# A change to a kernel

A Trainium2 kernel in raw Bass. Each change is traced through the code before it is run; then its result is given, and at the end why.

## The inputs

From the reference program:

~~~python
kernel_name = 'mk_metaformer_d1_conv_nchw384_r4_c982e1'
~~~

The reference program's inputs, by name, type and shape:

~~~text
x: float32 [4, 96, 56, 56]
L0_conv_w_v: float32 [96, 1, 3, 3]
L0_conv_b_v: float32 [96]
L0_conv_w_q: float32 [96, 1, 3, 3]
L0_conv_b_q: float32 [96]
L0_conv_w_k: float32 [96, 1, 3, 3]
L0_conv_b_k: float32 [96]
L0_conv_w_off1: float32 [96, 1, 3, 3]
L0_conv_b_off1: float32 [96]
L0_conv_ln_g: float32 [96]
L0_conv_ln_b: float32 [96]
L0_conv_w_off2: float32 [2, 96]
L0_conv_w_out: float32 [96, 96]
L0_ffn_gate_w: float32 [96, 4]
L0_ffn_gate_b: float32 [4]
L0_ffn_w1: float32 [4, 96, 384]
L0_ffn_b1: float32 [4, 384]
L0_ffn_w2: float32 [4, 384, 96]
L0_ffn_b2: float32 [4, 96]
~~~

## The kernel

This version passes the check below. Parts that the changes do not touch are left out, as marked.

~~~python
import concourse.bass as bass
from concourse import mybir
from contextlib import ExitStack
BATCH, C, H, W = 4, 96, 56, 56
PIX = H * W
HK, WK = H // 2, W // 2
SAMPLES = HK * WK
HEADS, HC = 12, 32
CH_PER_HEAD = C // HEADS
QUARTERS = HC // CH_PER_HEAD
QPIX = PIX // QUARTERS
SCALE = HC ** -0.5
EXPERTS, HID = 4, 4 * C
LN1_EPS, OFF_EPS, LN2_EPS = 1e-6, 1e-5, 1e-5
TP = 112
NT = PIX // TP
GRP = 4
NG = NT // GRP
GPIX = GRP * TP
SP = 98
NS = SAMPLES // SP
YPIX = QPIX // 2
NY = PIX // YPIX
HCH = 128
XC = C + EXPERTS
NCH = EXPERTS * HID // HCH
CPE = HID // HCH
TAPS = 9
OFF, KEY, VALUE, QUERY = range(4)
BLOCKS, CB = 3, 32
QT = NT // QUARTERS
QH = H // QUARTERS
QSAMP = SAMPLES // QUARTERS
# ... lines 34 to 40 left out
def jobs(b, name, number):
    return [(b, name, g) for g in range(number)]
def act_jobs():
    order = jobs(0, "xT", NG) + jobs(0, "pad", 2 * BLOCKS) + jobs(0, "offT", 2) + jobs(0, "offc", 2)
# ... lines 45 to 60 stand in the diff
    return order
def dve_jobs():
    order = jobs(0, "offs", 1)
    for b in range(BATCH):
        order += jobs(b, "kv", QUARTERS) + jobs(b, "y", NY) + jobs(b, "x1c", NG)
        if b + 1 < BATCH:
            order += jobs(b + 1, "offs", 1)
    return order
ACT_AT = {job: i for i, job in enumerate(act_jobs())}
DVE_AT = {job: i for i, job in enumerate(dve_jobs())}
CHUNKS = NG * NCH
OUTPUTS = NG * EXPERTS
FREE_OUTPUTS = EXPERTS
NORM_DVE = 4
GATHER_AFTER = 2
# ... lines 76 to 89 stand in the diff
        self.spread = {name: spread for name, _, spread, _ in stages}
        self.dve_us = {name: us for name, _, _, us in stages if us}
        ends = [0] + [start + spread for _, start, spread, _ in stages]
        assert all(end <= start for end, start in zip(ends, self.start.values())) and ends[-1] <= CHUNKS
    def at(self, name, g=0):
        return self.start[name] + self.spread[name] * g // (NG - 1)
    def last(self, name):
        return self.start[name] + self.spread[name]
    def needed(self, name):
        return max(0, (self.start[name] + self.spread[name] - 2) // CPE - 1)
    def outputs(self, name):
        made = max(0, (self.start[name] - 1) // CPE)
        number = max(self.needed(name), int((self.start[name] - 1) / CPE - OUTPUT_LAG), 0)
        assert number <= made
        return number
FIRST_PLAN, PLAN, LAST_PLAN = Plan(FIRST_ROUND), Plan(ROUND), Plan(LAST_ROUND)
for plan in (PLAN, LAST_PLAN):
    assert EXPERTS * (GATHER_AFTER + 1) <= plan.outputs("kv")
    assert plan.outputs("valT") < EXPERTS * (GATHER_AFTER + 2)
def build(nc, t, out):
# ... lines 110 to 113 left out
    with ExitStack() as ctx:
# ... lines 115 to 130 left out
        ident_gate = sb("ident_gate", [C, XC])
# ... lines 132 to 137 left out
        xT = sb("xT", [TP, BLOCKS * (2 * (QUARTERS + 1) + (QT - 2) * QUARTERS) * CB])
        valT = sb("valT", [TP, QUARTERS, QT, C])
# ... lines 140 to 145 left out
        x1T = big[0:TP, 0:NT * XC].rearrange("p (t c) -> p t c", c=XC)
        key_area = sb("key_area", [128, NS * C])
        key = key_area[:, 0:BLOCKS * QSAMP].rearrange("c (i p) -> c i p", i=BLOCKS)
        vs = key_area[0:SP, :].rearrange("p (n c) -> p n c", n=NS)
        keyT = sb("keyT", [SP, NS, C])
        kv_area = sb("kv_area", [128, QUARTERS * QUARTERS * C])
        kv = kv_area[0:C, :].rearrange("d (q i k c) -> d q i k c", q=QUARTERS, i=BLOCKS, k=QUARTERS)
        off = kv_area[:, 0:BLOCKS * QSAMP].rearrange("c (i p) -> c i p", i=BLOCKS)
        offT = kv_area[0:SP, BLOCKS * QSAMP:BLOCKS * QSAMP + NS * C].rearrange("p (n c) -> p n c", n=NS)
        mix_area = sb("mix_area", [128, QUARTERS * BLOCKS * C])
        mix = mix_area[:, :].rearrange("c (q i o) -> c q i o", q=QUARTERS, i=BLOCKS)
        offg = mix_area[0:C, 0:SAMPLES]
        st = sb("st", [128, NT, 6])
# ... lines 159 to 182 left out
        gateT = sb("gateT", [NT * EXPERTS, TP])
# ... lines 184 to 199 left out
        def tiles_of(s):
            if s == 0:
                return first_tiles[:, :, 0:QUARTERS, :]
            if s == QT - 1:
                return last_tiles[:, :, 1:, :]
            return inner_tiles[:, s - 1, :, :, :]
# ... lines 206 to 213 left out
        py = [pb(f"py{i}", [128, 512]) for i in range(2)]
# ... lines 215 to 224 left out
        act_full = sem("act_full")
        act_done = sem("act_done")
        dve_full = sem("dve_full")
        dve_done = sem("dve_done")
        dve_step = sem("dve_step")
        x_stats = sem("x_stats")
# ... lines 231 to 233 left out
        off_conv = sem("off_conv")
        key_conv = sem("key_conv")
        val_conv = sem("val_conv")
        query_conv = sem("query_conv")
# ... lines 238 to 246 left out
        x1_stats = sem("x1_stats")
# ... lines 248 to 257 left out
        gate_centred = sem("gate_centred")
# ... lines 259 to 271 left out
        def first(b):
            return b == 0
# ... lines 274 to 279 left out
        def acted(b, name, g=0):
            return act_job(b, name, g)[1]
        def dved(b, name, g=0):
            return dve_job(b, name, g)[1]
# ... lines 284 to 290 left out
        def x_of(b):
            return xbuf[b % 3][0:C, :]
        def gate_rows(b):
            return gates[b * NG:(b + 1) * NG, :].rearrange("g (r p) -> (g r) p", p=TP)
        def wait(eng, semaphore, value):
            if not (isinstance(value, int) and value <= 0):
                eng.wait_ge(semaphore, value)
# ... lines 298 to 345 left out
        def _(pe):
            def act_bank(b, name, g=0):
                i, done = act_job(b, name, g)
                wait(pe, act_done, done - 2)
                return pa[i]
# ... lines 351 to 354 left out
            def transposes(bank, ins, size, n):
                for k, piece in enumerate(ins):
                    last = nc.tensor.transpose(bank[0:n, k * size:(k + 1) * size], piece, ident[0:size, 0:size])
                return last
            def x_to_tokens(b, before=lambda g: None):
                pe.wait_ge(centred, 1)
                if not first(b):
                    pe.wait_ge(x_in[b], 16)
                for s in range(QT):
                    before(s)
                    if first(b):
                        for n, (start, end) in enumerate(X_PARTS):
                            if s == start:
                                pe.wait_ge(x_part[n], 16)
                    bank = act_bank(b, "xT", s)
                    for j in range(QUARTERS):
                        t0 = (j * QT + s) * TP
                        last = nc.tensor.matmul(bank[0:TP, j * C:(j + 1) * C], x_of(b)[:, t0:t0 + TP], ident_gate[:, 0:C], start=True, stop=True)
                    last.then_inc(act_full, 1)
            def halo(bank, at, pieces, rows):
                return nc.tensor.matmul(bank[:, at:at + W], pieces, ident[0:TP, rows * W:(rows + 1) * W], start=True, stop=True)
            def quarters_back(b, before=lambda g: None):
                for g in range(2 * BLOCKS):
# ... lines 378 to 391 left out
                    else:
                        halo(bank, 0, stationary(last_tiles[:, :, 0:QUARTERS, :], i), 1)
                        for k in range(TOP_TILES):
                            last = nc.tensor.transpose(bank[:, W + k * TP:W + (k + 1) * TP], stationary(tiles_of(k), i), ident[0:TP, 0:TP])
                        last.then_inc(act_full, 1)
            def to_samples(b, name, src, ready, count):
                pe.wait_ge(ready, count)
                for h in range(2):
                    bank = act_bank(b, name, h)
                    for i in range(BLOCKS):
                        last = nc.tensor.transpose(bank[0:SP, i * 128:(i + 1) * 128], src[:, i, h * SP:(h + 1) * SP], ident[:, :])
                    last.then_inc(act_full, 1)
            def convolve(number):
                for n in range(convolved[0], convolved[0] + number):
                    m, i, h = first_convs[n]
                    if n >= 2:
                        pe.wait_ge(conv_done, n - 1)
                    bank = ph[n % 2][:, 0:YPIX].rearrange("c (h w) -> c h w", w=W)
                    for k in range(TAPS):
                        dy, dx = k // 3 + h * (QH // 2), k % 3
                        last = nc.tensor.matmul(bank, diag_of[(m, i)][:, k, :], xpad[:, i, dy:dy + QH // 2, dx:dx + W], start=(k == 0), stop=(k == TAPS - 1))
                    last.then_inc(conv_full, 1)
                convolved[0] += number
            convolved = [0]
            def off_to_channels(b):
                pe.wait_ge(off_normed, b + 1)
                for g in range(2):
                    bank = act_bank(b, "offc", g)
                    transposes(bank, [offT[:, 4 * g + k, :] for k in range(4)], SP, C).then_inc(act_full, 1)
            def offsets(b):
                if first(b):
                    pe.wait_ge(consts_in, NCONST)
                pe.wait_ge(act_done, acted(b, "offc", 1))
                bank = dve_bank(b, "offs")
                for k in range(NS):
                    last = nc.tensor.matmul(bank[0:SP, 2 * k:2 * k + 2], offg[:, k * SP:(k + 1) * SP], woff2[:, :], start=True, stop=True)
                last.then_inc(dve_full, 1)
            def head(b):
                pe.wait_ge(tiles_zero, 1)
                x_to_tokens(b)
# ... lines 432 to 442 stand in the diff
                nc.tensor.matmul(py[0][0:C, 0:EXPERTS], mean_of, gate_w[:, :], start=True, stop=True).then_inc(gate_mean, 1)
            def rest(b, with_head, plan, chunks_to):
                chunks_to(plan.at("valT"))
                pe.wait_ge(val_conv, b + 1)
                if first(b):
                    pe.wait_ge(conv_done, VALUE_CONVS)
                for s in range(QT):
                    chunks_to(plan.at("valT", s))
                    bank = act_bank(b, "valT", s)
# ... lines 452 to 465 stand in the diff
                keyq = keyT[:, :, :].rearrange("p (q h) c -> p h q c", h=2)
                for q in range(QUARTERS):
                    pe.wait_ge(sampled, b * QUARTERS + q + 1)
                    bank = dve_bank(b, "kv", q)
                    for h in range(2):
                        last = nc.tensor.matmul(bank[0:C, 0:QUARTERS * C], vs[:, 2 * q + h, :], keyq[:, h], start=(h == 0), stop=(h == 1))
                    last.then_inc(dve_full, 1)
                for q in range(QUARTERS):
                    pe.wait_ge(dve_done, dved(b, "kv", q))
                    bank = act_bank(b, "mix", q)
                    for i in range(BLOCKS):
                        last = nc.tensor.matmul(bank[:, i * C:(i + 1) * C], kv[:, q, i, :, :].rearrange("d k c -> d (k c)"), wout[:, :], start=True, stop=True)
                    last.then_inc(act_full, 1)
                chunks_to(plan.at("y"))
# ... lines 480 to 486 stand in the diff
                    for i in range(BLOCKS):
# ... lines 488 to 509 stand in the diff
                    if g < NORM_DVE:
                        pe.wait_ge(x1_normed, b * 2 + g // 2 + 1)
                    else:
                        pe.wait_ge(x1_normed_act, b * (NG - NORM_DVE) + g - NORM_DVE + 1)
                    bank = dve_bank(b, "x1c", g)
                    transposes(bank, [x1T[:, GRP * g + k, 0:C] for k in range(GRP)], TP, C).then_inc(dve_full, 1)
                chunks_to(plan.at("gateT"))
                pe.wait_ge(gate_ready, b + 1)
                bank = act_bank(b, "gateT")
                transposes(bank, [gate[:, :, :, :].rearrange("p g e s -> p (g e s)")], TP, NT * EXPERTS).then_inc(act_full, 1)
                if with_head:
                    chunks_to(plan.at("offc"))
# ... lines 522 to 524 left out
            def experts(b):
                issued = [0]
                def second(k):
# ... lines 528 to 532 left out
                    nc.tensor.matmul(py[e % 2][0:C, 0:GPIX], w2[:, c, :], hid[:, k % 3, :], start=(j == 0), stop=(j == CPE - 1)).then_inc(hid_used, 1)
                def issue_to(end):
                    while issued[0] < end:
                        k = issued[0]
                        g, c = k // NCH, k % NCH
                        if c == 0:
                            pe.wait_ge(dve_done, dved(b, "x1c", g))
# ... lines 540 to 597 left out
        def _(act):
            def empty(b, name, g, dst, n, size, scale=1.0):
                i, full = act_job(b, name, g)
                act.wait_ge(act_full, full)
                src = pa[i][0:n, 0:size]
                if len(dst.shape) == 3:
                    src = src.rearrange("p (a c) -> p a c", a=dst.shape[1])
                nc.scalar.activation(dst, src, ACT.Copy, scale=scale).then_inc(act_done, 1)
            def scale(b, tiles):
                for n, tile in tiles:
                    last = nc.scalar.activation(tile, tile, ACT.Copy, scale=rstd[0:TP, n:n + 1])
                return last
            def x_to_tokens(b, before=lambda g: None):
                for s in range(QT):
                    before(s)
                    bank, full = act_job(b, "xT", s)
                    act.wait_ge(act_full, full)
                    nc.scalar.activation(tiles_of(s).rearrange("p i j c -> p j i c"),
                                         pa[bank][0:TP, 0:QUARTERS * C].rearrange("p (j i c) -> p j i c", j=QUARTERS, i=BLOCKS), ACT.Copy).then_inc(act_done, 1)
            def padded(b, before=lambda g: None):
                act.wait_ge(x_stats, b + 1)
                for s in reversed(range(TOP_TILES + 1, QT)):
                    scale(b, [(s * QUARTERS + j, tiles_of(s)[:, :, j, :]) for j in range(QUARTERS)]).then_inc(x_normed_act, 1)
                for g in range(2 * BLOCKS):
                    before(g)
                    i, low = g % BLOCKS, g // BLOCKS
                    bank, full = act_job(b, "pad", g)
                    act.wait_ge(act_full, full)
                    size, r = (LOW_PIX, 1 + 2 * TOP_TILES) if low else (TOP_PIX, 0)
                    nc.scalar.activation(xpad[:, i, r:r + size // W, 1:1 + W], pa[bank][:, 0:size].rearrange("c (h w) -> c h w", w=W), ACT.Copy).then_inc(act_done, 1)
            def samples(b, name, dst, size):
                for h in range(2):
                    bank, full = act_job(b, name, h)
                    act.wait_ge(act_full, full)
                    nc.scalar.activation(dst[:, h:NS:2, :].rearrange("p j (i c) -> p i j c", i=BLOCKS),
                                         pa[bank][0:SP, 0:BLOCKS * 128].rearrange("p (i j c) -> p i j c", i=BLOCKS, c=CB), ACT.Copy, scale=size).then_inc(act_done, 1)
            def off_to_samples(b):
                samples(b, "offT", offT, 1.0)
            def key_to_samples(b):
                samples(b, "keyT", keyT, SCALE)
            def off_gelu(b):
                for g in range(2):
                    i, full = act_job(b, "offc", g)
                    act.wait_ge(act_full, full)
                    nc.scalar.activation(offg[:, g * 4 * SP:(g + 1) * 4 * SP], pa[i][0:C, 0:4 * SP], ACT.Gelu, bias=ln_gb[:, 1:2], scale=ln_gb[:, 0:1]).then_inc(act_done, 1)
# ... lines 643 to 645 left out
            def convolved(start, end):
                for n in range(start, end):
                    m, i, h = first_convs[n]
                    dst = {VALUE: val, QUERY: query}[m][:, i, h * YPIX:(h + 1) * YPIX]
                    act.wait_ge(conv_full, n + 1)
                    nc.scalar.activation(dst, ph[n % 2][:, 0:YPIX], ACT.Identity, bias=conv_b[:, m, i:i + 1]).then_inc(conv_done, 1)
            def head(b):
                x_to_tokens(b)
# ... lines 654 to 665 stand in the diff
                for s in range(QT):
                    gelus_to(plan.at("valT", s))
                    bank, full = act_job(b, "valT", s)
                    act.wait_ge(act_full, full)
                    nc.scalar.activation(valT[:, :, s, :].rearrange("p j (i c) -> p i j c", i=BLOCKS),
                                         pa[bank][0:TP, 0:BLOCKS * 128].rearrange("p (i j c) -> p i j c", i=BLOCKS, c=CB), ACT.Copy).then_inc(act_done, 1)
                act.wait_ge(act_done, acted(b, "valT", QT - 1))
# ... lines 673 to 702 stand in the diff
                    i, full = dve_job(b, "x1c", g)
                    act.wait_ge(dve_full, full)
                    nc.scalar.activation(xh(b, g), pd[i][0:C, 0:GPIX], ACT.Copy).then_inc(x_high, 1)
                act.wait_ge(x1_stats, b + 1)
                for g in range(NG):
                    if NORM_DVE + g < NG:
                        scale(b, [(n, x1T[:, n, 0:C]) for n in range((NORM_DVE + g) * GRP, (NORM_DVE + g + 1) * GRP)]).then_inc(x1_normed_act, 1)
                    channels(g)
                gelus_to(plan.at("exp"))
                act.wait_ge(score_ready, b + 1)
                nc.scalar.activation(ex[:, :, :], sc[:, :, :], ACT.Exp).then_inc(score_exp, 1)
                gelus_to(plan.at("gateT"))
                empty(b, "gateT", 0, gateT[:, :], NT * EXPERTS, TP)
                act.wait_ge(act_done, acted(b, "gateT"))
                act.dma_start(gate_rows(b), gateT[:, :]).then_inc(gate_out, 16)
# ... lines 718 to 722 left out
            def experts(b):
                done = [0]
                def gelus_to(end):
                    while done[0] < end:
                        k = done[0]
                        act.wait_ge(hid_full, b * CHUNKS + k + 1)
                        nc.scalar.activation(hid[:, k % 3, :], ph[k % 2][:, 0:GPIX], ACT.Gelu, bias=b1[:, k % NCH:k % NCH + 1]).then_inc(hid_act, 1)
                        done[0] += 1
                return gelus_to
            def last_experts(b):
                for k in range(CHUNKS):
                    act.wait_ge(hid_full, b * CHUNKS + k + 1)
                    for dst, ready in ((hid_hi, hid_hi_ready), (hid, hid_act)):
                        nc.scalar.activation(dst[:, k % 3, :], ph[k % 2][:, 0:GPIX], ACT.Gelu, bias=b1[:, k % NCH:k % NCH + 1]).then_inc(ready, 1)
# ... lines 737 to 740 left out
            gelus_to = experts(0)
            rest(0, True, FIRST_PLAN, gelus_to)
            for b in range(1, BATCH - 1):
                rest(b, True, PLAN, gelus_to)
                gelus_to(CHUNKS)
                gelus_to = experts(b)
# ... lines 747 to 750 left out
        def _(dve):
# ... lines 752 to 761 left out
            v.tensor_scalar(ident_gate[:, 0:C], ident[0:C, 0:C], -1.0 / C, None, ALU.add).then_inc(centred, 1)
# ... lines 763 to 768 left out
            def statistics(np_, nt, eps, with_mean, turn):
# ... lines 770 to 778 left out
                link(v.tensor_scalar(A(sv), A(sv), 1.0 / C, eps, ALU.mult, ALU.add))
# ... lines 780 to 782 left out
                for n in range(3):
                    link(v.scalar_tensor_tensor(A(su), A(sv), -0.5, A(rstd), ALU.mult, ALU.mult))
                    link(v.tensor_tensor(A(su), A(su), A(rstd), ALU.mult))
                    ins = v.scalar_tensor_tensor(A(rstd), A(su), 1.5, A(rstd), ALU.add, ALU.mult)
                    if n < 2:
# ... lines 788 to 805 stand in the diff
                    ins = v.tensor_tensor(part, part, by[:, s, :, :, :].to_broadcast([TP, BLOCKS, QUARTERS, CB]), ALU.mult)
# ... lines 807 to 814 stand in the diff
                                    rstd[0:TP, tiles].rearrange("p (t o) -> p t o", o=1).to_broadcast([TP, 2 * GRP, C]), ALU.mult).then_inc(x1_normed, 1)
                turn(2.0)
            def tap(m, k, dst, stride, ready, blocks):
                dy, dx = k // 3, k % 3
                for i in blocks:
                    src = xpad[:, i, dy:dy + QH:stride, dx:dx + W:stride]
                    to = dst[:, i, :].rearrange("c (h w) -> c h w", w=W // stride)
                    w = conv_w[:, m, i, k:k + 1]
                    if k == 0:
                        tapped[(m, i)] = step(v.tensor_scalar(to, src, w, conv_b[:, m, i:i + 1], ALU.mult, ALU.add))
                        continue
                    need(tapped[(m, i)])
                    ins = v.scalar_tensor_tensor(to, src, w, to, ALU.mult, ALU.add)
                    if k < TAPS - 1:
                        tapped[(m, i)] = step(ins)
# ... lines 830 to 840 stand in the diff
                link(v.scalar_tensor_tensor(big, src, m, dst, ALU.mult, ALU.is_lt))
                link(v.tensor_tensor(dst, dst, big, ALU.subtract))
            def normalise_off(b, turn):
                for g in range(2):
                    dve.wait_ge(act_done, acted(b, "offT", g))
                    for k in range(g, NS, 2):
                        last = v.bn_stats(st[0:SP, k, :], offT[:, k, :])
                link(last)
                link(statistics(SP, NS, OFF_EPS, True, turn))
                turn(3.0)
                for k in range(NS):
                    last = v.tensor_scalar(offT[:, k, :], offT[:, k, :], mean[0:SP, k:k + 1], rstd[0:SP, k:k + 1], ALU.subtract, ALU.mult)
                last.then_inc(off_normed, 1)
            def raw_positions(b, turn):
                turn(0.0, "offc")
                turn(0.0, "offs")
                dve.wait_ge(dve_full, dved(b, "offs"))
                v.tensor_tensor(pz[:, :, :], pd[dve_job(b, "offs")[0]][0:SP, 0:2 * NS].rearrange("p (n k) -> p n k", k=2), ref[:, :, :], ALU.add).then_inc(dve_done, 1)
                dve.wait_ge(dve_done, dved(b, "offs"))
                turn(0.2, "tanh")
                v.tensor_copy(gt[:, :, :], pz[:, :, :]).then_inc(pos_raw, 1)
            def positions(b):
# ... lines 863 to 874 left out
                for r, a in enumerate((wi, wf)):
                    for c, d in enumerate((wi, wf)):
                        last = v.tensor_tensor(w4[:, :, r, c], a[:, :, 0], d[:, :, 1], ALU.mult)
                link(last)
            def value_tap(b, k):
                tap(VALUE, k, val, 1, val_conv, dve_blocks(b))
            def query_tap(b, k):
                tap(QUERY, k, query, 1, query_conv, dve_blocks(b))
            def head(b):
                norm_x(b, no_turn)
# ... lines 885 to 896 stand in the diff
                raw_positions(b, no_turn)
# ... lines 898 to 923 stand in the diff
                                w = w4[:, k, r, c:c + 1]
                                if r == c == 0:
                                    dve.wait_ge(gathered[k], (b + 1) * 32)
                                    counts[k] = step(v.tensor_scalar(vs[:, k, :], got[:, k, r, c, :], w, None, ALU.mult))
# ... lines 928 to 934 left out
                for q in range(QUARTERS):
                    dve.wait_ge(dve_full, dved(b, "kv", q))
                    v.tensor_tensor(kv[:, q, :, :, :].rearrange("d i k c -> d k i c"), pd[dve_job(b, "kv", q)[0]][0:C, 0:QUARTERS * C].rearrange("d (k i c) -> d k i c", k=QUARTERS, i=BLOCKS),
                                    head_mask[:, :].rearrange("d (o i c) -> d o i c", o=1, i=BLOCKS).to_broadcast([C, QUARTERS, BLOCKS, CB]), ALU.mult).then_inc(dve_done, 1)
                turn(0.0, "y")
# ... lines 940 to 960 stand in the diff
                link(v.tensor_reduce(mx[:, :], sc[:, :, :], AX.X, ALU.max))
                v.tensor_tensor(sc[:, :, :], sc[:, :, :], full(mx), ALU.subtract).then_inc(score_ready, 1)
                for g in range(NG):
                    dve.wait_ge(x_high, b * NG + g + 1)
                    v.tensor_tensor(xl(b, g), pd[dve_job(b, "x1c", g)[0]][0:C, 0:GPIX], xh(b, g).bitcast(f32), ALU.subtract).then_inc(dve_done, 1)
                    turn(0.7)
                if with_head:
                    dve.wait_ge(x1_normed_act, (b + 1) * (NG - NORM_DVE))
                    normalise_off(b + 1, turn)
                turn(5.0)
                for e in range(EXPERTS):
                    last = v.memset(rank[:, :, e], float(e))
                link(last)
# ... lines 974 to 987 left out
                v.tensor_tensor(gate[:, :, :, :].rearrange("p g e s -> p g s e"), ex[:, :, :].rearrange("p (g s) e -> p g s e", s=GRP),
                                mx[:, :].rearrange("p (g s o) -> p g s o", s=GRP, o=1).to_broadcast([TP, NG, GRP, EXPERTS]), ALU.mult).then_inc(gate_ready, 1)
# ... lines 990 to 999 left out
            def experts(b):
                done = [0]
                def outputs_to(end):
                    while done[0] < end:
                        g, e = done[0] // EXPERTS, done[0] % EXPERTS
                        dve.wait_ge(hid_used, b * CHUNKS + (done[0] + 1) * CPE)
                        if e % 2 == 0:
                            dve.wait_ge(gate_in[e // 2], 16 * (b * NG + g + 1))
                        dve.wait_ge(ye_summed, b * OUTPUTS + done[0] + 1)
                        v.scalar_tensor_tensor(ye[0:C, e, :], py[e % 2][0:C, 0:GPIX], b2[:, e:e + 1], gate_all[0:C, e, :], ALU.add, ALU.mult).then_inc(ye_ready, 1)
                        done[0] += 1
                return outputs_to
            def beside(plan, outputs_to):
                stages = list(plan.dve_us)
                at, spent = [0], [0.0]
                def turn(us, name=None):
                    spent[0] += us
                    if at[0] < len(stages):
                        this = stages[at[0]]
                        before = plan.outputs(stages[at[0] - 1]) if at[0] else 0
                        late = 0 if at[0] else GATES_US
                        part = min(1.0, max(0.0, spent[0] - late) / max(plan.dve_us[this] - late, 1.0))
                        outputs_to(round(before + (plan.outputs(this) - before) * part))
                    if name and name not in plan.dve_us:
                        outputs_to(plan.needed(name))
                    elif name:
                        assert this == name, (this, name)
                        outputs_to(plan.outputs(name))
                        at[0] += 1
                        spent[0] = 0.0
                return turn
# ... lines 1031 to 1034 left out
            def last_experts(b):
                outputs_to = experts(b)
                for k in range(CHUNKS):
                    dve.wait_ge(hid_act, b * CHUNKS + k + 1)
                    wait(dve, hid_used, b * CHUNKS + k - 1)
                    v.tensor_tensor(hid_lo[:, k % 2, :], hid[:, k % 3, :], hid_hi[:, k % 3, :].bitcast(f32), ALU.subtract).then_inc(hid_lo_ready, 1)
                    if k >= CPE + 1 and (k - 1) % CPE == 0:
                        outputs_to((k - 1) // CPE)
                outputs_to(OUTPUTS)
            def no_turn(us, name=None):
                pass
            head(0)
            rest(0, True, no_turn)
            for b in range(1, BATCH - 1):
                outputs_to = experts(b - 1)
                rest(b, True, beside(PLAN, outputs_to))
                outputs_to(OUTPUTS)
            outputs_to = experts(BATCH - 2)
            rest(BATCH - 1, False, beside(LAST_PLAN, outputs_to))
            outputs_to(OUTPUTS)
            last_experts(BATCH - 1)
        @blk.gpsimd
        def _(pool):
# ... lines 1058 to 1076 left out
            for m, i in ((VALUE, 0), (VALUE, 1), (QUERY, 0), (QUERY, 1)):
                p.tensor_tensor(diag_of[(m, i)], ident[:, :].rearrange("c (o d) -> c o d", o=1).to_broadcast([128, TAPS, 128]),
                                conv_w[:, m, i, :].rearrange("c (k o) -> c k o", o=1).to_broadcast([128, TAPS, 128]), ALU.mult).then_inc(diag_ready, 1)
# ... lines 1080 to 1122 left out
~~~

## The check

Each version is built for the chip and then run in the instruction-level simulator with its race detector on. The run must end, and the outputs must be finite and agree with the reference within bounds. A version can fail by a data race, a semaphore race, a deadlock, NaN or inf, wrong values, a read of memory that it has not written, or a refusal by the build. The simulator fills memory that was never written with NaN and refuses most reads of bytes that still belong to an earlier tile.

## Change 1, to the kernel above

~~~diff
--- before.py
+++ after.py
@@ -45,16 +45,14 @@
     for b in range(BATCH):
         more = b + 1 < BATCH
         order += jobs(b, "valT", QT)
-        if b == 0:
-            order += jobs(0, "keyT", 2)
         if more:
-            order += jobs(b + 1, "xT", NG) + jobs(b + 1, "pad", 2 * BLOCKS)
-        order += jobs(b, "mix", QUARTERS)
+            order += jobs(b + 1, "xT", NG)
+        order += jobs(b, "keyT", 2)
+        if more:
+            order += jobs(b + 1, "pad", 2 * BLOCKS)
+        order += jobs(b, "mix", QUARTERS) + jobs(b, "x1T", NG)
         if more:
             order += jobs(b + 1, "offT", 2)
-        order += jobs(b, "x1T", NG)
-        if more:
-            order += jobs(b + 1, "keyT", 2)
         order += jobs(b, "gateT", 1)
         if more:
             order += jobs(b + 1, "offc", 2)
@@ -76,14 +74,14 @@
 QUERY_AHEAD = 2
 VALUE_AHEAD = 2
 GATES_US = 4
-FIRST_ROUND = [("valT", 0, 0, 0), ("xT", 0, 0, 0), ("pad", 0, 0, 0), ("kv", 0, 0, 0), ("y", 0, 0, 0), ("offT", 0, 0, 0), ("x1T", 0, 0, 0),
-               ("keyT", 0, 0, 0), ("x1c", 0, 0, 0), ("exp", 0, 0, 0), ("gateT", 4, 0, 0), ("offc", 5, 0, 0), ("offs", 6, 0, 0), ("tanh", 6, 0, 0), ("end", 6, 0, 0)]
-ROUND = [("valT", 28, 2, 19), ("xT", 37, 2, 0), ("pad", 47, 2, 25), ("kv", 54, 0, 0.5), ("y", 57, 0, 9),
-         ("offT", 58, 0, 19), ("x1T", 60, 2, 0.5), ("keyT", 62, 0, 1), ("x1c", 66, 3, 10), ("exp", 71, 0, 0), ("gateT", 77, 0, 14), ("offc", 79, 0, 0),
+FIRST_ROUND = [("valT", 0, 0, 0), ("xT", 0, 0, 0), ("keyT", 0, 0, 0), ("pad", 0, 0, 0), ("kv", 0, 0, 0), ("y", 0, 0, 0), ("offT", 0, 0, 0),
+               ("x1c", 0, 0, 0), ("exp", 0, 0, 0), ("gateT", 4, 0, 0), ("offc", 5, 0, 0), ("offs", 6, 0, 0), ("tanh", 6, 0, 0), ("end", 6, 0, 0)]
+ROUND = [("valT", 28, 2, 19), ("xT", 32, 2, 0), ("keyT", 38, 0, 0), ("pad", 48, 3, 0), ("kv", 54, 0, 42), ("y", 57, 2, 3), ("offT", 61, 0, 0),
+         ("x1c", 64, 3, 24), ("exp", 70, 0, 0), ("gateT", 76, 0, 18), ("offc", 78, 0, 0),
          ("offs", 82, 0, 0), ("tanh", 83, 0, 5), ("end", 84, 0, 4)]
 OUTPUT_LAG = 1
-LAST_ROUND = [("valT", 26, 2, 19), ("kv", 58, 0, 27), ("y", 58, 0, 9), ("x1T", 60, 2, 16),
-              ("x1c", 66, 3, 8), ("exp", 71, 0, 0), ("gateT", 78, 0, 12), ("end", 84, 0, 1)]
+LAST_ROUND = [("valT", 26, 2, 19), ("keyT", 36, 0, 0), ("kv", 54, 0, 33), ("y", 56, 2, 3),
+              ("x1c", 64, 3, 16), ("exp", 70, 0, 0), ("gateT", 76, 0, 10), ("end", 84, 0, 1)]
 class Plan:
     def __init__(self, stages):
         self.start = {name: start for name, start, _, _ in stages}
@@ -432,11 +430,10 @@
                 quarters_back(b)
                 pe.wait_ge(act_done, acted(b, "pad", 2 * BLOCKS - 1))
                 pe.wait_ge(diag_ready, 2)
-                convolve(2)
+                convolve(3)
                 to_samples(b, "offT", off, off_conv, 1)
                 convolve(1)
                 off_to_channels(b)
-                convolve(1)
                 offsets(b)
                 pe.wait_ge(mean_filled, 1)
                 pe.wait_ge(consts_in, NCONST)
@@ -452,14 +449,17 @@
                     for i in range(BLOCKS):
                         last = nc.tensor.transpose(bank[0:TP, i * 128:(i + 1) * 128], val[:, i, s::QT], ident[:, :])
                     last.then_inc(act_full, 1)
+                if with_head:
+                    chunks_to(plan.at("xT"))
+                    x_to_tokens(b + 1, lambda g: chunks_to(plan.at("xT", g)))
                 if first(b):
                     pe.wait_ge(diag_ready, 4)
                     convolve(2)
-                    to_samples(b, "keyT", key, key_conv, 1)
+                chunks_to(plan.at("keyT"))
+                to_samples(b, "keyT", key, key_conv, b + 1)
+                if first(b):
                     convolve(2)
                 if with_head:
-                    chunks_to(plan.at("xT"))
-                    x_to_tokens(b + 1, lambda g: chunks_to(plan.at("xT", g)))
                     chunks_to(plan.at("pad"))
                     quarters_back(b + 1, lambda g: chunks_to(plan.at("pad", g)))
                 chunks_to(plan.at("kv"))
@@ -480,7 +480,16 @@
                 pe.wait_ge(query_conv, b + 1)
                 if first(b):
                     pe.wait_ge(conv_done, len(first_convs))
+                if first(b):
+                    pe.wait_ge(gate_centred, 1)
+                def x1_to_tokens(g):
+                    pe.wait_ge(dve_done, dved(b, "y", g + 1))
+                    bank = act_bank(b, "x1T", g)
+                    for k in range(GRP):
+                        last = nc.tensor.matmul(bank[0:TP, k * XC:(k + 1) * XC], x_of(b)[:, (GRP * g + k) * TP:(GRP * g + k + 1) * TP], ident_gate[:, :], start=True, stop=True)
+                    last.then_inc(act_full, 1)
                 for n in range(NY):
+                    chunks_to(plan.at("y", min(n, NG - 1)))
                     q, h = n // 2, n % 2
                     pe.wait_ge(act_done, acted(b, "mix", q))
                     bank = dve_bank(b, "y", n)
@@ -488,22 +497,12 @@
                         last = nc.tensor.matmul(bank[0:C, 0:YPIX], mix[:, q, i, :], query[:, i, h * YPIX:(h + 1) * YPIX],
                                                 start=(i == 0), stop=(i == BLOCKS - 1))
                     last.then_inc(dve_full, 1)
+                    if n >= 2:
+                        x1_to_tokens(n - 2)
+                x1_to_tokens(NG - 1)
                 if with_head:
                     chunks_to(plan.at("offT"))
                     to_samples(b + 1, "offT", off, off_conv, b + 2)
-                chunks_to(plan.at("x1T"))
-                if first(b):
-                    pe.wait_ge(gate_centred, 1)
-                for g in range(NG):
-                    chunks_to(plan.at("x1T", g))
-                    pe.wait_ge(dve_done, dved(b, "y", min(NY - 1, ((g + 1) * GPIX - 1) // YPIX)))
-                    bank = act_bank(b, "x1T", g)
-                    for k in range(GRP):
-                        last = nc.tensor.matmul(bank[0:TP, k * XC:(k + 1) * XC], x_of(b)[:, (GRP * g + k) * TP:(GRP * g + k + 1) * TP], ident_gate[:, :], start=True, stop=True)
-                    last.then_inc(act_full, 1)
-                if with_head:
-                    chunks_to(plan.at("keyT"))
-                    to_samples(b + 1, "keyT", key, key_conv, b + 2)
                 chunks_to(plan.at("x1c"))
                 for g in range(NG):
                     chunks_to(plan.at("x1c", g))
@@ -654,12 +653,11 @@
                 act.wait_ge(pad_zero, 1)
                 padded(b)
                 act.wait_ge(conv_in, 32)
-                convolved(0, 2)
+                convolved(0, 3)
                 off_to_samples(b)
-                convolved(2, 3)
+                convolved(3, 4)
                 act.wait_ge(consts_in, NCONST)
                 off_gelu(b)
-                convolved(3, 4)
                 limit_positions(b)
             def rest(b, with_head, plan, gelus_to):
                 gelus_to(plan.at("valT"))
@@ -673,30 +671,30 @@
                 for start in (0, ODD_BASE * 2 * C - C):
                     act.dma_start(flat[start:start + PIX * C].rearrange("(j p k) -> p j k", j=QUARTERS, p=TP),
                                   valT[:, :, :, :].rearrange("p j s c -> p j (s c)")).then_inc(table_out, 16)
+                if with_head:
+                    gelus_to(plan.at("xT"))
+                    x_to_tokens(b + 1, lambda g: gelus_to(plan.at("xT", g)))
                 if first(b):
                     act.wait_ge(weights_split, 1)
                     convolved(4, 6)
-                    key_to_samples(b)
+                gelus_to(plan.at("keyT"))
+                key_to_samples(b)
+                if first(b):
                     convolved(6, 8)
                 if with_head:
-                    gelus_to(plan.at("xT"))
-                    x_to_tokens(b + 1, lambda g: gelus_to(plan.at("xT", g)))
                     gelus_to(plan.at("pad"))
                     padded(b + 1, lambda g: gelus_to(plan.at("pad", g)))
                 gelus_to(plan.at("kv"))
                 for q in range(QUARTERS):
                     empty(b, "mix", q, mix[:, q, :, :], 128, BLOCKS * C)
+                gelus_to(plan.at("y"))
+                act.wait_ge(dve_done, dved(b, "kv", QUARTERS - 1))
+                for g in range(NG):
+                    gelus_to(plan.at("y", g))
+                    empty(b, "x1T", g, x1T[:, GRP * g:GRP * (g + 1), :], TP, GRP * XC)
                 if with_head:
                     gelus_to(plan.at("offT"))
                     off_to_samples(b + 1)
-                gelus_to(plan.at("x1T"))
-                act.wait_ge(dve_done, dved(b, "kv", QUARTERS - 1))
-                for g in range(NG):
-                    gelus_to(plan.at("x1T", g))
-                    empty(b, "x1T", g, x1T[:, GRP * g:GRP * (g + 1), :], TP, GRP * XC)
-                if with_head:
-                    gelus_to(plan.at("keyT"))
-                    key_to_samples(b + 1)
                 gelus_to(plan.at("x1c"))
                 def channels(g):
                     gelus_to(plan.at("x1c", g))
@@ -788,18 +786,21 @@
                         link(ins)
                 turn(1.9)
                 return ins
-            def norm_tokens(b, tile, name, back, eps, stats, turn):
-                for g in range(NG):
-                    dve.wait_ge(act_done, acted(b, name, g))
-                    for k in range(GRP * g, GRP * (g + 1)):
-                        last = v.bn_stats(st[0:TP, k, :], tile(k))
-                    turn(0.7)
+            def bn(b, g, tile, name):
+                dve.wait_ge(act_done, acted(b, name, g))
+                for k in range(GRP * g, GRP * (g + 1)):
+                    last = v.bn_stats(st[0:TP, k, :], tile(k))
+                return last
+            def norm_tokens(b, last, back, eps, stats, turn):
                 link(last)
                 statistics(TP, NT, eps, False, turn).then_inc(stats, 1)
                 dve.wait_ge(stats, b + 1)
                 turn(0.0, back)
             def norm_x(b, turn):
-                norm_tokens(b, lambda n: tiles_of(n // QUARTERS)[:, :, n % QUARTERS, :], "xT", "pad", LN1_EPS, x_stats, turn)
+                for g in range(NG):
+                    last = bn(b, g, lambda n: tiles_of(n // QUARTERS)[:, :, n % QUARTERS, :], "xT")
+                    turn(0.7)
+                norm_tokens(b, last, "pad", LN1_EPS, x_stats, turn)
                 by = rstd[0:TP, :].rearrange("p (s o j u) -> p s o j u", j=QUARTERS, o=1, u=1)
                 for s in range(TOP_TILES + 1):
                     part = tiles_of(s)
@@ -807,8 +808,8 @@
                     if s >= TOP_TILES - 1:
                         ins.then_inc(x_normed, 1)
                 turn(2.0)
-            def norm_x1(b, turn):
-                norm_tokens(b, lambda n: x1T[:, n, 0:C], "x1T", "x1c", LN2_EPS, x1_stats, turn)
+            def norm_x1(b, last, turn):
+                norm_tokens(b, last, "x1c", LN2_EPS, x1_stats, turn)
                 for g in range(0, NORM_DVE, 2):
                     tiles = slice(GRP * g, GRP * (g + 2))
                     v.tensor_tensor(x1T[:, tiles, 0:C], x1T[:, tiles, 0:C],
@@ -830,11 +831,10 @@
                     elif i == blocks[-1]:
                         ins.then_inc(ready, 1)
             tapped = {}
-            def off_key_tap(k):
-                if k < TAPS:
-                    tap(OFF, k, off, 2, off_conv, range(BLOCKS))
-                else:
-                    tap(KEY, k - TAPS, key, 2, key_conv, range(BLOCKS))
+            def off_tap(k):
+                tap(OFF, k, off, 2, off_conv, range(BLOCKS))
+            def key_tap(k):
+                tap(KEY, k, key, 2, key_conv, range(BLOCKS))
             def floor(dst, src, big, m=1.0):
                 link(v.tensor_scalar(dst, src, m, 8388608.0, ALU.mult, ALU.add))
                 link(v.tensor_scalar(dst, dst, 8388608.0, None, ALU.subtract))
@@ -885,12 +885,10 @@
                 dve.wait_ge(conv_in, 32)
                 dve.wait_ge(act_done, acted(b, "pad", 2 * BLOCKS - 1))
                 for k in range(TAPS):
-                    off_key_tap(k)
-                for k in range(4):
+                    off_tap(k)
+                for k in range(TAPS):
                     value_tap(b, k)
                 normalise_off(b, no_turn)
-                for k in range(4, TAPS):
-                    value_tap(b, k)
                 dve.wait_ge(consts_in, NCONST)
                 link(v.tensor_copy(w1_hi[:, :], w1))
                 v.tensor_tensor(w1_lo[:, :], w1, w1_hi[:, :].bitcast(f32), ALU.subtract).then_inc(weights_split, 1)
@@ -898,26 +896,28 @@
                 dve.wait_ge(gate_mean, 1)
                 v.tensor_tensor(ident_gate[:, C:XC], gate_w[:, :], py[0][0:C, 0:EXPERTS], ALU.subtract).then_inc(gate_centred, 1)
                 positions(b)
-                for k in range(TAPS):
-                    off_key_tap(TAPS + k)
             def rest(b, with_head, turn):
                 for k in range(TAPS if first(b) else VALUE_AHEAD, TAPS):
                     turn(2.7, "valT" if k == TAPS - 1 else None)
                     value_tap(b, k)
                     if k == VALUE_AHEAD:
                         positions(b)
+                for k in range(TAPS):
+                    turn(0.9)
+                    key_tap(k)
+                turn(0.0, "keyT")
+                if with_head:
+                    turn(0.0, "xT")
+                    norm_x(b + 1, turn)
                 for k in range(0 if first(b) else QUERY_AHEAD, TAPS):
                     turn(2.7)
                     query_tap(b, k)
                 if first(b):
                     split_w2()
-                if with_head:
-                    turn(0.0, "xT")
-                    norm_x(b + 1, turn)
                 turn(6.0, "kv")
                 counts = {}
-                for half in range(2):
-                    tiles = range(half * NS // 2, (half + 1) * NS // 2)
+                for q in range(QUARTERS):
+                    tiles = range(2 * q, 2 * q + 2)
                     for r in range(2):
                         for c in range(2):
                             for k in tiles:
@@ -940,21 +940,24 @@
                 if with_head:
                     dve.wait_ge(act_done, acted(b + 1, "pad", 2 * BLOCKS - 1))
                     dve.wait_ge(act_full, acted(b, "mix", QUARTERS - 1))
+                tokens1 = lambda n: x1T[:, n, 0:C]
                 for m in range(NY):
                     if with_head:
-                        off_key_tap(2 * m)
-                        off_key_tap(2 * m + 1)
+                        off_tap(m)
                     dve.wait_ge(dve_full, dved(b, "y", m))
                     px = slice(m * YPIX, (m + 1) * YPIX)
                     v.tensor_tensor(x_of(b)[:, px], pd[dve_job(b, "y", m)[0]][0:C, 0:YPIX], x_of(b)[:, px], ALU.add).then_inc(dve_done, 1)
-                if with_head:
-                    off_key_tap(2 * NY)
-                    off_key_tap(2 * NY + 1)
+                    turn(1.4)
+                    if m >= 3:
+                        bn(b, m - 3, tokens1, "x1T")
+                        turn(0.7)
+                if with_head:
+                    off_tap(NY)
                     turn(0.0, "offT")
-                turn(0.0, "x1T")
-                if with_head:
-                    turn(0.0, "keyT")
-                norm_x1(b, turn)
+                for g in range(NG - 2, NG):
+                    last = bn(b, g, tokens1, "x1T")
+                    turn(0.7)
+                norm_x1(b, last, turn)
                 full = lambda m: m[:, :].rearrange("p (t o) -> p t o", o=1).to_broadcast([TP, NT, EXPERTS])
                 link(v.tensor_tensor(sc[:, :, :], x1T[:, :, C:XC], full(rstd[0:TP, :]), ALU.mult))
                 link(v.tensor_tensor(sc[:, :, :], sc[:, :, :], gate_b[:, :].rearrange("p (o e) -> p o e", o=1).to_broadcast([TP, NT, EXPERTS]), ALU.add))
~~~

### Trace

1. Hunks in order.
- act_jobs: the `pa` order becomes valT, xT(b+1), keyT(b), pad(b+1), mix, x1T, offT(b+1), gateT, offc.
- Plans: new chunk counts; `x1T` leaves the plan and `keyT` sits between xT and pad.
- PE head: `convolve(3)` then `convolve(1)`.
- PE rest: xT(b+1) moves before keyT, and keyT is now of batch b.
- PE y loop: x1T matmuls are woven in two steps behind; the old x1T and keyT(b+1) blocks go.
- ACT head and rest: the same reorder.
- norm_tokens is split into `bn` and the rest; `off_key_tap` is split into `off_tap` and `key_tap`.
- DVE head: key taps leave, and all value taps precede normalise_off.
- DVE rest: key taps, then norm_x(b+1), then query taps. The gather loop goes by quarters (two tiles each).
- DVE y loop: one off tap per m, and bn of x1T from m=3.

2. Sizes: QSAMP=196, NS=8, NG=7, YPIX=392, NY=8, CPE=3. Does x1_to_tokens(g) read summed pixels only? It reads up to pixel 448(g+1)-1 and waits for `dved(b, "y", g + 1)`. For g=0, 447 lies in y1. For g=3, 1791 lies in y4. For g=6, 3135 lies in y7. The removed formula gives the same numbers, so this holds.

3. Is there a cycle in the y loop? PE issues y0, y1, y2, then x1T(0), which needs y1. DVE does y0 to y3, then bn(0), which needs ACT x1T(0). PE's y3 follows x1T(0), which needs only y1. At the end PE does y7, x1T(5) (needs y6), x1T(6) (needs y7). DVE finishes m=7 with bn(4), then bn(5) and bn(6). ACT empties x1T after mix in the act_jobs order. No cycle appears.

4. Off taps: `off_tap(m)` for m=0..7 and `off_tap(NY)`, which is tap 8, make nine taps. `off` aliases kv_area; `dve.wait_ge(act_full, acted(b, "mix", QUARTERS - 1))` covers PE's reads of kv. The new ACT x1T writes into `big` come after `act.wait_ge(dve_done, dved(b, "kv", QUARTERS - 1))`, as did the old ones.

5. PE job order against ACT: PE runs valT, xT, keyT, pad, kv, mix, y with x1T, offT, and ACT the same. In the head, PE's three convolutions, offT, one convolution and offc match ACT's convolved(0,3), off_to_samples, convolved(3,4), off_gelu.

6. Moved read of `xpad`. `tap` reads `src = xpad[:, i, dy:dy + QH:stride, dx:dx + W:stride]` for QUERY too. Formerly the query taps of batch b came before norm_x(b+1). They now follow it:
 - `norm_x(b + 1, turn)`
 - `for k in range(0 if first(b) else QUERY_AHEAD, TAPS): ... query_tap(b, k)`.
xpad is one buffer with no batch index, and batch b+1 overwrites it in ACT's `padded(b+1)`: `nc.scalar.activation(xpad[:, i, r:r + size // W, 1:1 + W], pa[bank]...)`. What holds that write until DVE has finished reading?

7. ACT's waits there: `act.wait_ge(x_stats, b + 1)` called with b+1, so value 2 for the first round. DVE raises x_stats inside norm_x(1), through `statistics(...).then_inc(stats, 1)`, before any query tap of batch 0. Formerly that increment stood behind the query taps and so closed the hazard. The next wait is `act.wait_ge(act_full, full)` for the pad job. PE fills that bank from tiles that norm_x scales (x_normed) or that ACT scales (x_normed_act). Both are signalled before or independently of the query taps.

8. Could query_conv reach PE or ACT earlier? The printed wait is `pe.wait_ge(query_conv, b + 1)` after the mix matmuls, later in PE order than pad. `padded` is printed whole and has none. Part of PE's quarters_back is left out; its printed lines have no such wait.

9. Could the expert chunks order it? For b=0 DVE uses `no_turn` and FIRST_PLAN has pad at 0, so nothing is exchanged. For b≥1, PE's chunks 48 to 51 before and during pad depend on outputs DVE makes by `turn(0.0, back)` with back="pad": needed is (48+3-2)//3-1 = 15, done inside norm_x and before the query taps. This too gives no order behind them.

10. Run for b=0: DVE does value taps, nine key taps, norm_x(1) up to x_stats=2 and x_normed, scales the low tiles, then query taps 0 to 8 on its blocks of xpad. ACT meanwhile has xT, conv 4,5, keyT, conv 6,7; none waits for DVE's query taps. It then writes xpad rows of batch 1. ACT and DVE are independent processors that meet only at semaphores, as the Trainium skill's architecture overview states, so a read of xpad by DVE and a write by ACT are unordered. Query of batch 0 may also mix in pixels of batch 1.

11. Second place: key_area. `key` is columns 0..587 and `vs` is columns 0..767 on 98 partitions, so they overlap. PE's keyT transposes read key, and DVE writes `vs[:, k, :]` after `dve.wait_ge(gathered[k], (b + 1) * 32)`. Formerly keyT(0) preceded xT(1) in the job order, so norm_x's wait on act_done for xT covered it. Now xT(1) precedes keyT(0), so act_done at xT says nothing of keyT. For b≥1, turn "kv" reaches 16 outputs, that is 48 chunks of hid_used, past PE's keyT at chunk 38, so that closes. For b=0, no_turn removes it, and no printed wait replaces it; split_w2 is left out.

12. key writes against old vs reads: key taps of b+1 come after DVE has waited on dve_full of kv(b), whose matmuls read vs, so this closes.

13. Weighing: the xpad hazard arises in every round with a head and the key_area hazard in the first. Both are unordered accesses to the same SBUF bytes, and neither can block. A race report is met before wrong outputs are compared. The forecast is a data race, first on xpad or key_area in batch 0; only a wait in an unprinted line could spare it.

Verdict before the run: it fails with a data race (chance of passing: 7 in 100).

### Result

The version failed with a data race.

~~~text
RaceCondition: Single-core race (core 0)
WRITE(key_area) without proper synchronization with prior op READ(key_area) which is PE instruction #182, but this WRITE is only synchronized with PE instructions through #163.
Prior Instruction I-491 :  PE Matmult wait:S[act_done]>=30 out=[dt.float32@pa1_set:[[512, 98], [1, 128]]] in=[dt.float32@ident_set:[[128, 128], [1, 128]], dt.float32@key_area_set:[[768, 128], [1, 98]]] start_tensor_calc=True stop_tensor_calc=True is_transpose=True tile_size=(128, 128) tile_position=(0, 0) 
Current Instruction I-5640 : DVE TensorScalarPtr wait:S[gathered0]>=32 out=[dt.float32@key_area_set:[[768, 98], [1, 96]]] in=[dt.float32@big_set:[[3072, 98], [1, 96]], dt.float32@w4_set:[[32, 98], [1, 1]]] op0=AluOpType.mult reverse0=False op1=AluOpType.bypass reverse1=False apply_transpose=False is_tensor_scalar_addr=False is_scalar_tensor_tensor=False is_tensor_tensor_scan=False negate_second_output=False  update:S[dve_step]++1
~~~

## Trying a fix

Step 11 found it: the DVE write after `gathered0>=32` is a `vs` write, and PE #182 is a keyT transpose of `key`, beyond #163. DVE must wait for act_done of keyT 1. The xpad hazard of steps 6 to 10 needs `query_conv` before ACT's pad writes.

~~~diff
--- before.py
+++ after.py
@@ -618,4 +618,5 @@
                 for s in reversed(range(TOP_TILES + 1, QT)):
                     scale(b, [(s * QUARTERS + j, tiles_of(s)[:, :, j, :]) for j in range(QUARTERS)]).then_inc(x_normed_act, 1)
+                wait(act, query_conv, b)
                 for g in range(2 * BLOCKS):
                     before(g)
@@ -916,4 +917,5 @@
                     split_w2()
                 turn(6.0, "kv")
+                dve.wait_ge(act_done, acted(b, "keyT", 1))
                 counts = {}
                 for q in range(QUARTERS):
~~~

ACT empties keyT only after PE's transposes, so act_done orders them before `vs`. The `query_conv` wait puts every query tap before the pad writes. The new risk is a deadlock: during the query taps DVE asks for at most 15 outputs, 45 chunks, while PE and ACT have reached 48, so none is expected. Left-out lines may still hide another hazard that the first report masked. Chance of passing: 77 in 100.

The patched version deadlocked.

~~~text
DeadlockException: Deadlock detected!
simulate(): machine quiescent with 36 timeline(s) still parked — deadlock:
  core 0 I-196: parked on SemWait { wait: SyncWait { sync_type: semaphore, id: 160, ant_name: Some("ye_ready"), wait_mode: sem_ge_imm, wait_value: Some(82), wait_reg: None }, receive_overhead_ns: 0 }
  core 0 I-3046: parked on DeviceAcquire { device: Engine { engine: PE, component: WAIT_STAGE }, role: OTHER, parts: DeviceParts { mask: 65535, mode: 0 } }
  core 0 I-3046: parked on SemWait { wait: SyncWait { sync_type: semaphore, id: 118, ant_name: Some("dve_done"), wait_mode: sem_ge_imm, wait_value: Some(77), wait_reg: None }, receive_overhead_ns: 29 }
  core 0 I-3047: parked on DeviceAcquire { device: Engine { engine: PE, component: WAIT_STAGE }, role: OTHER, parts: DeviceParts { mask: 65535, mode: 0 } }
[cut]
~~~

### A second try, on top of the first

The race report is gone; a plan fault now shows. The message is cut and omits DVE's wait. `dve_done` 77 is batch 3's x1c(3), likely PE's two-bank wait for x1c(5), where `at("x1c", 5)` gives 66 chunks, so likely 65 in hid_used. DVE has spent 2.0 + 3 * 0.7 = 4.1 after x1c(2). LAST_ROUND's `("gateT", 76, 0, 10)` makes `turn(0.7)` ask round(20 + 4 * 0.41) = 22 outputs, hid_used 66. PE waits for DVE's x1c(3), and DVE waits for PE's next chunk. The change set this off by starting x1c at 64 instead of 66 and cutting gateT to 10. The repair can slow that demand; ROUND's 18, with the same x1c and gateT starts, asks 21.

~~~diff
--- before.py
+++ after.py
@@ -82,5 +82,5 @@
 OUTPUT_LAG = 1
 LAST_ROUND = [("valT", 26, 2, 19), ("keyT", 36, 0, 0), ("kv", 54, 0, 33), ("y", 56, 2, 3),
-              ("x1c", 64, 3, 16), ("exp", 70, 0, 0), ("gateT", 76, 0, 10), ("end", 84, 0, 1)]
+              ("x1c", 64, 3, 16), ("exp", 70, 0, 0), ("gateT", 76, 0, 18), ("end", 84, 0, 1)]
 class Plan:
     def __init__(self, stages):
~~~

With 18, DVE asks 21 outputs through x1c(5) and 22 only after x1c(6), when PE has issued 67 chunks. The opposite risk is asking too few before Exp: 70 chunks need 21 outputs to free the output banks, and 22 are made by then. The named gateT stage still brings 24. What remains is that the cut message concerns another wait, since `ye_ready` 82 rests on left-out lines. Chance of passing: 76 in 100.

The patched version passed the check.

The run confirms the three edits together; no run tests one alone, and the patched version was not run on a chip. The patch cures the race. It gives up ACT's pad writes beside DVE's query taps, and LAST_ROUND's `gateT` value of 10. PE's two-bank wait and the 65 in `hid_used` are guesses at left-out lines, and the `ye_ready` 82 stays unexplained.

## Why change 1 failed

A write must be synchronised with another engine's earlier read of the same bytes; the first message says so of DVE's write and PE's read of `key_area`. Before the change keyT(0) preceded xT(1), so `norm_x`'s wait on `act_done` for xT covered the transposes. A chip is exposed too: the Trainium skill's architecture overview calls unsynchronised access by independent engines a real hazard. Whether the write would overtake the read there is not run.

The second fault is one of pacing: before DVE answers a wait of PE, `turn` must not ask for an output whose count in `hid_used` PE reaches only after that wait. That is a reading of the code. The last run fits it, but no printed message shows DVE's wait. Before the change LAST_ROUND began x1c at 66, with 21 outputs, and gateT at 78 with 12. After x1c(2) DVE asked round(21 + 3 * 4.1 / 12) = 22, and PE had 66 + 3 * 5 // 6 = 68 chunks at x1c(5), so 67 in `hid_used`, one more than the 66 that 22 outputs need.

The trace in hindsight. Step 11 decided the first fault: it names the lost xT cover and batch 0. One count is false: step 9's "chunks 48 to 51 before and during pad"; with six pad jobs `at("pad", 5)` is 48 + 3*5//6 = 50. Its conclusion stands.

The xpad race of steps 6 to 10, which step 13 ranks beside this one, is not shown by any run. The printed lines support it, and the patched version closes it with `wait(act, query_conv, b)`, called with b+1. Steps 8 and 11 rested partly on left-out lines (`quarters_back`, `split_w2`); the first message settles step 11's doubt.

The deadlock of the last round lies outside the trace: step 3 looks for a cycle only in the y loop, and step 9 weighs the plan only around pad. LAST_ROUND's x1c and gateT numbers were not worked through.

To carry over. When jobs on a counted semaphore are reordered, list each wait that ordered the reuse of a buffer, by another view or by the next batch, only because of the old order, and check the first batch apart, where pacing turns are no-ops. When a plan's numbers change, work out for each round the outputs that one engine asks for at each wait of the other, the last round included.
